# A change to a kernel

A Trainium2 kernel in Tile. Each change is traced through the code before it is run; then its result is given, and at the end why.

## The kernel

This version passes the check below.

~~~python
from contextlib import ExitStack
import concourse.bass as bass
import concourse.tile as tile
from concourse import bass_isa, mybir
from concourse.masks import make_identity
from concourse._compat import with_exitstack
F32 = mybir.dt.float32
I32 = mybir.dt.int32
U32 = mybir.dt.uint32
I16 = mybir.dt.int16
U16 = mybir.dt.uint16
AF = mybir.ActivationFunctionType
ALU = mybir.AluOpType
AX = mybir.AxisListType
PSUM = bass.MemoryType.PSUM
DRAM = bass.MemoryType.DRAM
P = 128
EPS = 1e-5
QMAX = 32767.0
TINY = 1e-12
TWO16 = 65536.0
def bc(ap, axis, n):
    u = ap.unsqueeze(axis)
    shape = list(u.shape)
    shape[axis] = n
    return u.to_broadcast(shape)
@with_exitstack
def tile_xattn_ffn_d2(
    ctx: ExitStack,
    tc: tile.TileContext,
    x,
    cx,
    mask,
    w_gate,
    w_up,
    w_down,
    wq,
    bq,
    wk,
    bk,
    wv,
    bv,
    wo,
    bo,
    gamma,
    beta,
    w1b,
    w2,
    b2,
    wr,
    br,
    out,
):
    nc = tc.nc
    B, S, D = x.shape
    KD = D // P
    H0 = 16
    HD0 = D // H0
    I0 = w_gate.shape[0]
    M0 = I0 // P
    HD1 = 64
    D1 = H0 * HD1
    M1 = D1 // P
    E = b2.shape[0]
    FF = 1024
    MF = FF // P
    NB = (B * S - E) // P + E
    dram = ctx.enter_context(tc.tile_pool(name="dram", bufs=1, space=DRAM))
    x1_d = dram.tile([B, P, D], F32, name="x1_d")
    x2_d = dram.tile([B, P, D], F32, name="x2_d")
    xn_d = dram.tile([B * P, D], F32, name="xn_d")
    ys_d = dram.tile([NB * P, D], F32, name="ys_d")
    const = ctx.enter_context(tc.tile_pool(name="const", bufs=1, side="left"))
    small = ctx.enter_context(tc.tile_pool(name="small", bufs=4, side="left"))
    ident = const.tile([P, P], F32, name="ident")
    make_identity(nc, ident)
    neghalf = const.tile([P, 4], F32, name="neghalf")
    nc.gpsimd.memset(neghalf, -0.5)
    kacc = const.tile([E, D], F32, name="kacc")
    def ln_stats(tiles, n, tag):
        mv = small.tile([P, n, 2], F32, tag=f"mv{tag}", name=f"mv{tag}")
        for i, t in enumerate(tiles):
            st = small.tile([P, 6], F32, tag=f"st{tag}", name=f"st{tag}")
            nc.vector.bn_stats(st, t)
            nc.vector.bn_aggr(mv[:, i, :], st)
        ve = small.tile([P, n], F32, tag=f"ve{tag}", name=f"ve{tag}")
        nc.vector.tensor_scalar_add(ve, mv[:, :, 1], EPS)
        rstd = small.tile([P, n], F32, tag=f"rs{tag}", name=f"rs{tag}")
        nc.gpsimd.tensor_tensor(rstd, ve, neghalf[:, :n], ALU.pow)
        return mv, rstd
    def ln_apply(dst, src, mv, rstd, i):
        nc.vector.tensor_scalar(
            dst, src, mv[:, i, 0:1], rstd[:, i : i + 1], ALU.subtract, ALU.mult
        )
    def global_absmax(parts, name):
        m = const.tile([P, 1], F32, name=f"m_{name}")
        nc.vector.tensor_reduce(m, parts, AX.X, ALU.max)
        g = const.tile([P, 1], F32, name=f"g_{name}")
        nc.gpsimd.partition_all_reduce(g, m, P, bass_isa.ReduceOp.max)
        return g
    def scale_of(g, factor, name):
        s = const.tile([P, 1], F32, name=f"s_{name}")
        nc.vector.tensor_scalar(s, g, factor / QMAX, TINY, ALU.mult, ALU.max)
        i = const.tile([P, 1], F32, name=f"i_{name}")
        nc.vector.reciprocal(i, s)
        return s, i
    xqp = tc.tile_pool(name="xqp", bufs=1, side="right")
    xqT = xqp.__enter__().tile([P, KD, B * P], F32, name="xqT")
    wpool = tc.tile_pool(name="w0", bufs=1, side="left")
    wp = wpool.__enter__()
    wuT = wp.tile([P, KD, I0], F32, name="wuT")
    wgT = wp.tile([P, KD, I0], F32, name="wgT")
    wdT = wp.tile([P, M0, D], F32, name="wdT")
    with (
        tc.tile_pool(name="xn1p", bufs=1, side="left") as xnp,
        tc.tile_pool(name="aload", bufs=2, side="left") as ld,
        tc.tile_pool(name="awork", bufs=2, side="left") as wk_,
        tc.tile_pool(name="a_sc", bufs=2, space=PSUM) as psc,
        tc.tile_pool(name="a_pt", bufs=2, space=PSUM) as ppt,
        tc.tile_pool(name="a_o", bufs=1, space=PSUM) as po,
        tc.tile_pool(name="a_tr", bufs=1, space=PSUM) as ptr,
    ):
        xn1 = xnp.tile([P, B, D], F32, name="xn1")
        amax_x = xnp.tile([P, B], F32, name="amax_x")
        hpc = P // HD0
        bmask = xnp.tile([P, hpc], F32, name="bmask")
        nc.gpsimd.memset(bmask, HD0**-0.5)
        nc.gpsimd.affine_select(
            out=bmask, in_=bmask, pattern=[[-HD0, hpc]], compare_op=ALU.is_ge,
            fill=0.0, base=0, channel_multiplier=1,
        )
        nc.gpsimd.affine_select(
            out=bmask, in_=bmask, pattern=[[HD0, hpc]], compare_op=ALU.is_ge,
            fill=0.0, base=HD0 - 1, channel_multiplier=-1,
        )
        other = xnp.tile([P, E, E], F32, name="other")
        nc.gpsimd.memset(other, 1.0)
        nc.gpsimd.affine_select(
            out=other, in_=other, pattern=[[1, E], [-1, E]], compare_op=ALU.not_equal,
            fill=0.0, base=0, channel_multiplier=0,
        )
        ones8 = xnp.tile([E, E], F32, name="ones8")
        nc.gpsimd.memset(ones8, 1.0)
        groups = B // 4
        def load(g):
            xg = ld.tile([P, 4, D], F32, tag="xg", name="xg")
            nc.sync.dma_start(out=xg, in_=x[4 * g : 4 * g + 4].rearrange("b s d -> s b d"))
            cg = ld.tile([P, 4, D], F32, tag="cg", name="cg")
            nc.sync.dma_start(out=cg, in_=cx[4 * g : 4 * g + 4].rearrange("b s d -> s b d"))
            mg = ld.tile([P, 4, P], I32, tag="mg", name="mg")
            nc.sync.dma_start(out=mg, in_=mask[4 * g : 4 * g + 4].rearrange("b q k -> q b k"))
            return xg, cg, mg
        first = load(0)
        def lpbq(w, dst, name):
            no, ni = w.shape
            a, nb = no // P, ni // 32
            wt = ld.tile([P, a, ni], F32, tag="wt", name=f"wt_{name}")
            nc.scalar.dma_start(out=wt, in_=w.rearrange("(a p) i -> p a i", p=P))
            flat = wt.rearrange("p a (n k) -> p (a n) k", k=32)
            sc = small.tile([P, a * nb], F32, tag="wsc", name=f"wsc_{name}")
            nc.vector.tensor_reduce(sc, flat, AX.X, ALU.max, apply_absolute_value=True)
            nc.vector.tensor_scalar(sc, sc, 1.0 / 7.0, TINY, ALU.mult, ALU.max)
            inv = small.tile([P, a * nb], F32, tag="winv", name=f"winv_{name}")
            nc.vector.reciprocal(inv, sc)
            wi = ld.tile([P, a * nb, 32], I16, tag="wi", name=f"wi_{name}")
            nc.vector.tensor_tensor(wi, flat, bc(inv, 2, 32), ALU.mult)
            nc.vector.tensor_scalar(wi, wi, 7.0, -8.0, ALU.min, ALU.max)
            nc.vector.tensor_tensor(flat, wi, bc(sc, 2, 32), ALU.mult)
            for k in range(ni // P):
                for a0 in range(0, a, 4):
                    n = min(4, a - a0)
                    ps = ppt.tile([P, 4, P], F32, tag="pt", name="ps_w")
                    for i in range(n):
                        nc.tensor.transpose(
                            ps[:, i, :], wt[:, a0 + i, k * P : (k + 1) * P], ident
                        )
                    nc.scalar.copy(
                        dst[:, k, a0 * P : (a0 + n) * P],
                        ps[:, :n, :].rearrange("p i o -> p (i o)"),
                    )
        lpbq(w_up, wuT, "u")
        lpbq(w_gate, wgT, "g")
        lpbq(w_down, wdT, "d")
        b2s = xnp.tile([E, D], F32, name="b2s")
        nc.scalar.dma_start(out=b2s, in_=b2)
        rb1 = xnp.tile([P, E, MF], F32, name="rb1")
        nc.scalar.dma_start(
            out=rb1, in_=w1b.rearrange("(e p) f -> p e f", p=P)[:, :, KD * FF :]
        )
        nc.vector.tensor_scalar_max(rb1, rb1, 0.0)
        ps_k = po.tile([P, 512], F32, tag="o", name="ps_b2")
        nc.tensor.matmul(ps_k[:E, :D], lhsT=ones8, rhs=b2s, start=True, stop=True)
        nc.vector.tensor_copy(kacc, ps_k[:E, :D])
        def unrouted(e):
            w2e = ld.tile([P, MF, D], F32, tag="w2e", name="w2e", bufs=1)
            nc.scalar.dma_start(
                out=w2e, in_=w2[e * P : (e + 1) * P, :].rearrange("p (c d) -> p c d", d=D)
            )
            lt = wk_.tile([P, MF, E], F32, tag="lt", name="lt")
            nc.vector.tensor_tensor(
                lt, bc(rb1[:, e, :], 2, E), bc(other[:, e, :], 1, MF), ALU.mult
            )
            ps = ptr.tile([P, 512], F32, tag="tr", name="ps_r")
            for c in range(MF):
                nc.tensor.matmul(
                    ps[:E, :D], lhsT=lt[:, c, :], rhs=w2e[:, c, :],
                    start=(c == 0), stop=(c == MF - 1),
                )
            nc.vector.tensor_tensor(kacc, ps[:E, :D], kacc, ALU.add)
        loaded = {0: first}
        def pre(b):
            g, i = divmod(b, 4)
            if i == 0:
                xg, cg, mg = loaded.pop(g)
                if g + 1 < groups:
                    loaded[g + 1] = load(g + 1)
                mneg = wk_.tile([P, 4, P], F32, tag="mneg", name="mneg")
                nc.gpsimd.tensor_scalar_mul(mneg, mg, -10000.0)
                mv, rstd = ln_stats([xg[:, n, :] for n in range(4)], 4, "a")
                grp.update(xg=xg, cg=cg, mneg=mneg, mv=mv, rstd=rstd)
            xg, cg = grp["xg"], grp["cg"]
            xn = wk_.tile([P, D], F32, tag="xn", name="xn")
            ln_apply(xn, xg[:, i, :], grp["mv"], grp["rstd"], i)
            tr = ptr.tile([P, 4, P], F32, tag="tr", name="tr")
            for k in range(KD):
                nc.tensor.transpose(tr[:, k, :], xn[:, k * P : (k + 1) * P], ident)
                nc.tensor.transpose(tr[:, 2 + k, :], cg[:, i, k * P : (k + 1) * P], ident)
            qkT = wk_.tile([P, 4, P], F32, tag="qkT", name="qkT")
            nc.vector.tensor_copy(qkT, tr)
            kblk = wk_.tile([P, KD, hpc, P], F32, tag="kblk", name="kblk")
            for k in range(KD):
                nc.gpsimd.tensor_tensor(
                    kblk[:, k], bc(qkT[:, 2 + k, :], 1, hpc), bc(bmask, 2, P), ALU.mult
                )
            sums = small.tile([P, H0], F32, tag="sums", name="sums")
            return dict(
                x=xg[:, i, :], c=cg[:, i, :], mneg=grp["mneg"][:, i, :], qkT=qkT, kblk=kblk,
                sums=sums, pr={},
            )
        def scores(s, k):
            sc_ps = psc.tile([P, hpc, P], F32, tag="sc", name="sc_ps")
            for j in range(0, hpc, 4):
                nc.tensor.matmul(
                    sc_ps[:, j : j + 4, :], lhsT=s["qkT"][:, k, :],
                    rhs=s["kblk"][:, k, j : j + 4, :], start=True, stop=True,
                )
            sc = wk_.tile([P, hpc, P], F32, tag="sc", name="sc")
            nc.vector.tensor_tensor(sc, sc_ps, bc(s["mneg"], 1, hpc), ALU.add)
            nmax = small.tile([P, hpc], F32, tag="nmax", name="nmax")
            nc.vector.tensor_reduce(nmax, sc, AX.X, ALU.max, negate=True)
            pr = wk_.tile([P, hpc, P], F32, tag="pr", name="pr")
            for h in range(hpc):
                hh = k * hpc + h
                nc.scalar.activation(
                    pr[:, h, :], sc[:, h, :], AF.Exp, bias=nmax[:, h : h + 1],
                    accum_out=s["sums"][:, hh : hh + 1],
                )
            s["pr"][k] = pr
        def values(s, k):
            pr = s["pr"].pop(k)
            prT = wk_.tile([P, hpc, P], F32, tag="prT", name="prT")
            for j in range(0, hpc, 4):
                pt = ppt.tile([P, 4, P], F32, tag="pt", name="pt")
                for h in range(4):
                    nc.tensor.transpose(pt[:, h, :], pr[:, j + h, :], ident)
                if j == 0:
                    nc.scalar.copy(prT[:, j : j + 4, :], pt)
                else:
                    nc.vector.tensor_copy(prT[:, j : j + 4, :], pt)
            if k == 0:
                s["o"] = po.tile([P, 512], F32, tag="o", name="o_ps")
            for h in range(hpc):
                cols = slice((k * hpc + h) * HD0, (k * hpc + h + 1) * HD0)
                nc.tensor.matmul(
                    s["o"][:, cols], lhsT=prT[:, h, :], rhs=s["c"][:, cols],
                    start=True, stop=True,
                )
        def finish(s, b):
            rsum = small.tile([P, H0], F32, tag="rsum", name="rsum")
            nc.vector.reciprocal(rsum, s["sums"])
            x1 = wk_.tile([P, D], F32, tag="x1", name="x1")
            nc.vector.tensor_tensor(
                x1.rearrange("p (h d) -> p h d", d=HD0),
                s["o"][:, :D].rearrange("p (h d) -> p h d", d=HD0),
                bc(rsum, 2, HD0), ALU.mult,
            )
            nc.gpsimd.tensor_tensor(x1, x1, s["x"], ALU.add)
            nc.sync.dma_start(out=x1_d[b], in_=x1)
            mv1, rstd1 = ln_stats([x1], 1, "b")
            ln_apply(xn1[:, b, :], x1, mv1, rstd1, 0)
            nc.vector.tensor_reduce(
                amax_x[:, b : b + 1], xn1[:, b, :], AX.X, ALU.max,
                apply_absolute_value=True,
            )
        grp = {}
        states = {0: pre(0)}
        scores(states[0], 0)
        for b in range(B):
            for k in range(KD):
                if k == 0 and b + 1 < B:
                    states[b + 1] = pre(b + 1)
                nb, nk = divmod(b * KD + k + 1, KD)
                if nb < B:
                    scores(states[nb], nk)
                values(states[b], k)
            finish(states.pop(b), b)
            if b % 4 == 3 and b // 4 < E:
                unrouted(b // 4)
        s_x, i_x = scale_of(global_absmax(amax_x, "x"), 1.0, "x")
        for b in range(B):
            q16 = wk_.tile([P, D], I16, tag="q16", name="q16")
            nc.vector.tensor_scalar_mul(q16, xn1[:, b, :], i_x)
            xq = wk_.tile([P, D], F32, tag="xq", name="xq")
            nc.scalar.activation(xq, q16, AF.Copy, scale=s_x)
            pt = ppt.tile([P, 4, P], F32, tag="pt", name="pt_x")
            for k in range(KD):
                nc.tensor.transpose(pt[:, k, :], xq[:, k * P : (k + 1) * P], ident)
            nc.vector.tensor_copy(xqT[:, :, b * P : (b + 1) * P], pt[:, :KD, :])
    TB = 512
    NT = B * P // TB
    with (
        tc.tile_pool(name="u16p", bufs=1, side="left") as up,
        tc.tile_pool(name="r1p", bufs=NT, side="left") as rp,
        tc.tile_pool(name="b_mm", bufs=4, space=PSUM) as pmm,
        tc.tile_pool(name="b_dn", bufs=3, space=PSUM) as pdn,
    ):
        HM = M0 // 2
        amax = {
            n: up.tile([P, NT, 2], F32, name=f"amax_{n}") for n in ("u", "g", "s", "o")
        }
        def absmax(n, t, r):
            for i in range(2):
                nc.vector.tensor_reduce(
                    amax[n][:, t, i : i + 1], r[:, i * HM : (i + 1) * HM, :], AX.XY,
                    ALU.max, apply_absolute_value=True,
                )
        def project(wT, n):
            tiles = []
            for t in range(NT):
                r = rp.tile([P, M0, TB], F32, tag="r1", name="r1")
                for m in range(M0):
                    ps = pmm.tile([P, TB], F32, tag="mm", name="ps_mm")
                    for k in range(KD):
                        nc.tensor.matmul(
                            ps, lhsT=wT[:, k, m * P : (m + 1) * P],
                            rhs=xqT[:, k, t * TB : (t + 1) * TB],
                            start=(k == 0), stop=(k == KD - 1),
                        )
                    nc.scalar.copy(r[:, m, :], ps)
                absmax(n, t, r)
                tiles.append(r)
            return tiles
        def flat(a):
            return a.rearrange("p t i -> p (t i)")
        ups = project(wuT, "u")
        s_u, i_u = scale_of(global_absmax(flat(amax["u"]), "u"), 1.0, "u")
        u16 = []
        for t in range(NT):
            u = up.tile([P, M0, TB], I16, tag=f"u16_{t}", name=f"u16_{t}")
            nc.vector.tensor_scalar_mul(u, ups[t], i_u)
            u16.append(u)
        gates = project(wgT, "g")
        xqp.__exit__(None, None, None)
        s_g, i_g = scale_of(global_absmax(flat(amax["g"]), "g"), 1.0, "g")
        with tc.tile_pool(name="bel", bufs=2, side="right") as el:
            for t in range(NT):
                for i in range(2):
                    r = gates[t][:, i * HM : (i + 1) * HM, :]
                    g16 = el.tile([P, HM, TB], I16, tag="g16", name="g16")
                    nc.vector.tensor_scalar_mul(g16, r, i_g)
                    sig = el.tile([P, HM, TB], F32, tag="sig", name="sig")
                    nc.scalar.activation(sig, g16, AF.Sigmoid, scale=s_g)
                    s16 = el.tile([P, HM, TB], U16, tag="s16", name="s16")
                    nc.vector.tensor_scalar_mul(s16, sig, TWO16)
                    nc.vector.scalar_tensor_tensor(r, g16, s_g, s16, ALU.mult, ALU.mult)
                absmax("s", t, gates[t])
            s_s, i_s = scale_of(global_absmax(flat(amax["s"]), "s"), 1.0 / TWO16, "s")
            k_s = const.tile([P, 1], F32, name="k_s")
            nc.vector.tensor_scalar_mul(k_s, i_s, 1.0 / TWO16)
            for t in range(NT):
                for i in range(2):
                    r = gates[t][:, i * HM : (i + 1) * HM, :]
                    g16 = el.tile([P, HM, TB], I16, tag="g16", name="gs16")
                    nc.vector.tensor_scalar_mul(g16, r, k_s)
                    nc.vector.scalar_tensor_tensor(
                        r, g16, s_s, u16[t][:, i * HM : (i + 1) * HM, :], ALU.mult, ALU.mult
                    )
                absmax("o", t, gates[t])
        g_o = const.tile([P, 1], F32, name="g_ou")
        nc.vector.tensor_tensor(
            g_o, global_absmax(flat(amax["o"]), "o"), s_u, ALU.mult
        )
        s_o, i_o = scale_of(g_o, 1.0, "o")
        k_o = const.tile([P, 1], F32, name="k_o")
        nc.vector.tensor_tensor(k_o, i_o, s_u, ALU.mult)
        with tc.tile_pool(name="bdn", bufs=2, side="right") as dn:
            for t in range(NT):
                for i in range(2):
                    cols = slice(i * 256, (i + 1) * 256)
                    b0 = t * 4 + i * 2
                    x1 = dn.tile([P, 2, D], F32, tag="x1", name="x1r")
                    nc.sync.dma_start(out=x1, in_=x1_d[b0 : b0 + 2].rearrange("b s d -> s b d"))
                    o16 = dn.tile([P, M0, 256], I16, tag="o16", name="o16")
                    nc.vector.tensor_scalar_mul(o16, gates[t][:, :, cols], k_o)
                    oq = dn.tile([P, M0, 256], F32, tag="oq", name="oq")
                    nc.scalar.activation(oq, o16, AF.Copy, scale=s_o)
                    x2 = dn.tile([P, 2, D], F32, tag="x2", name="x2")
                    ps = pdn.tile([P, 2, D], F32, tag="dn", name="ps_dn")
                    for j in range(2):
                        for m in range(M0):
                            nc.tensor.matmul(
                                ps[:, j, :], lhsT=oq[:, m, j * P : (j + 1) * P],
                                rhs=wdT[:, m, :], start=(m == 0), stop=(m == M0 - 1),
                            )
                    nc.vector.tensor_tensor(x2, ps, x1, ALU.add)
                    nc.sync.dma_start(out=x2_d[b0 : b0 + 2].rearrange("b s d -> s b d"), in_=x2)
    wpool.__exit__(None, None, None)
    res = ctx.enter_context(tc.tile_pool(name="res", bufs=1, side="left"))
    x3 = res.tile([P, B, D], F32, name="x3")
    onehot = res.tile([P, B, E], F32, name="onehot")
    iota_i = res.tile([P, P], I32, name="iota_i")
    nc.gpsimd.iota(iota_i, pattern=[[1, P]], base=0, channel_multiplier=0)
    iota = res.tile([P, P], F32, name="iota")
    nc.vector.tensor_copy(iota, iota_i)
    with (
        tc.tile_pool(name="cw", bufs=1, side="left") as cw,
        tc.tile_pool(name="cqkv", bufs=2, side="left") as qkv,
        tc.tile_pool(name="cld", bufs=2, side="left") as ld,
        tc.tile_pool(name="cwork", bufs=2, side="left") as wk_,
        tc.tile_pool(name="c_mm", bufs=2, space=PSUM) as pmm,
        tc.tile_pool(name="c_sc", bufs=1, space=PSUM) as psc,
        tc.tile_pool(name="c_pt", bufs=2, space=PSUM) as ppt,
        tc.tile_pool(name="c_o", bufs=2, space=PSUM) as po,
    ):
        wq_s = cw.tile([P, KD, D1], F32, name="wq_s")
        wk_s = cw.tile([P, KD, D1], F32, name="wk_s")
        wv_s = cw.tile([P, KD, D1], F32, name="wv_s")
        for t_, w_ in ((wq_s, wq), (wk_s, wk), (wv_s, wv)):
            nc.scalar.dma_start(out=t_, in_=w_.rearrange("(k p) n -> p k n", p=P))
        wo_s = cw.tile([P, M1, D], F32, name="wo_s")
        nc.scalar.dma_start(out=wo_s, in_=wo.rearrange("(m p) d -> p m d", p=P))
        wr_s = cw.tile([P, KD, E], F32, name="wr_s")
        nc.scalar.dma_start(out=wr_s, in_=wr.rearrange("(k p) e -> p k e", p=P))
        bqk = cw.tile([P, 2, M1], F32, name="bqk")
        with nc.allow_non_contiguous_dma(reason="biases by partition, 4 KB each"):
            nc.scalar.dma_start(out=bqk[:, 0, :], in_=bq.rearrange("(m p) -> p m", p=P))
            nc.scalar.dma_start(out=bqk[:, 1, :], in_=bk.rearrange("(m p) -> p m", p=P))
        rows = {}
        for n, v in (("bv", bv), ("bo", bo), ("gamma", gamma), ("beta", beta), ("br", br)):
            rows[n] = cw.tile([P, v.shape[0]], F32, name=f"row_{n}")
            nc.scalar.dma_start(out=rows[n], in_=v.partition_broadcast(P))
        G = 2
        TG = G * P
        def load_c(g):
            b0 = g * G
            x2 = ld.tile([P, G, D], F32, tag="x2", name="x2c")
            nc.sync.dma_start(out=x2, in_=x2_d[b0 : b0 + G].rearrange("b s d -> s b d"))
            cg = ld.tile([P, G, D], F32, tag="cg", name="cgc")
            nc.sync.dma_start(out=cg, in_=cx[b0 : b0 + G].rearrange("b s d -> s b d"))
            return x2, cg
        def project_c(g, x2, cg, s):
            r = wk_.tile([P, G, D], F32, tag="r", name="r")
            mv, rstd = ln_stats([x2[:, i, :] for i in range(G)], G, "c")
            for i in range(G):
                ln_apply(r[:, i, :], x2[:, i, :], mv, rstd, i)
            rb = wk_.tile([P, G, D], F32, tag="rb", name="rb")
            nc.gpsimd.tensor_tensor(rb, r, bc(rows["bo"], 1, G), ALU.add)
            rT = wk_.tile([P, KD, TG], F32, tag="rT", name="rT")
            cT = wk_.tile([P, KD, TG], F32, tag="cT", name="cT")
            qT = qkv.tile([P, M1, TG], F32, tag="qT", name="qT")
            kT = qkv.tile([P, M1, TG], F32, tag="kT", name="kT")
            v = qkv.tile([P, G, D1], F32, tag="v", name="v")
            s.update(x2=x2, rb=rb, qT=qT, kT=kT, v=v)
            for src, dst in ((cg, cT), (r, rT)):
                pt = pmm.tile([P, KD, TG], F32, tag="mm", name="pt_c")
                for k in range(KD):
                    for i in range(G):
                        nc.tensor.transpose(
                            pt[:, k, i * P : (i + 1) * P],
                            src[:, i, k * P : (k + 1) * P], ident,
                        )
                nc.vector.tensor_copy(dst, pt)
            yield
            for m in range(M1):
                ps = pmm.tile([P, 2, TG], F32, tag="mm", name="ps_qk")
                for j, (w_, src) in enumerate(((wk_s, cT), (wq_s, rT))):
                    for k in range(KD):
                        nc.tensor.matmul(
                            ps[:, j, :], lhsT=w_[:, k, m * P : (m + 1) * P],
                            rhs=src[:, k, :], start=(k == 0), stop=(k == KD - 1),
                        )
                nc.scalar.activation(
                    kT[:, m, :], ps[:, 0, :], AF.Identity, bias=bqk[:, 1, m : m + 1]
                )
                nc.vector.tensor_scalar(
                    qT[:, m, :], ps[:, 1, :], bqk[:, 0, m : m + 1], HD1**-0.5,
                    ALU.add, ALU.mult,
                )
                yield
            for i in range(G):
                for n in range(0, D1, 512):
                    ps = pmm.tile([P, 512], F32, tag="mm", name="ps_v")
                    for k in range(KD):
                        nc.tensor.matmul(
                            ps, lhsT=cT[:, k, i * P : (i + 1) * P],
                            rhs=wv_s[:, k, n : n + 512],
                            start=(k == 0), stop=(k == KD - 1),
                        )
                    nc.vector.tensor_tensor(
                        v[:, i, n : n + 512], ps, rows["bv"][:, n : n + 512], ALU.add
                    )
                    yield
        def scores_c(s, i, hf, u):
            tok = slice(i * P, (i + 1) * P)
            pr = wk_.tile([P, 8, P], F32, tag="pr", name="pr_c")
            sums = small.tile([P, 8], F32, tag="sumsc", name="sumsc")
            u.update(pr=pr, sums=sums)
            scs = [psc.tile([P, 4, P], F32, tag=f"sc{p}", name=f"sc_c{p}") for p in range(2)]
            for mm in range(4):
                m = hf * 4 + mm
                for par in range(2):
                    half = slice(par * HD1, (par + 1) * HD1)
                    nc.tensor.matmul(
                        scs[par][:, mm, :], lhsT=s["qT"][half, m, tok],
                        rhs=s["kT"][half, m, tok], start=True, stop=True,
                    )
            for par in range(2):
                nmax = small.tile([P, 4], F32, tag="nmaxc", name="nmaxc")
                nc.vector.tensor_reduce(nmax, scs[par], AX.X, ALU.max, negate=True)
                for mm in range(4):
                    h = 2 * mm + par
                    nc.scalar.activation(
                        pr[:, h, :], scs[par][:, mm, :], AF.Exp, bias=nmax[:, mm : mm + 1],
                        accum_out=sums[:, h : h + 1],
                    )
        def transpose_c(u):
            rsum = small.tile([P, 8], F32, tag="rsumc", name="rsumc")
            nc.vector.reciprocal(rsum, u["sums"])
            prT = wk_.tile([P, 8, P], F32, tag="prT", name="prT_c")
            u.update(prT=prT)
            pr = u["pr"]
            for j, eng in ((0, nc.vector), (4, nc.gpsimd)):
                eng.tensor_tensor(
                    pr[:, j : j + 4, :], pr[:, j : j + 4, :], bc(rsum[:, j : j + 4], 2, P),
                    ALU.mult,
                )
            for j in range(0, 8, 4):
                pt = ppt.tile([P, 4, P], F32, tag="pt", name="pt_p")
                for h in range(4):
                    nc.tensor.transpose(pt[:, h, :], pr[:, j + h, :], ident)
                if j == 0:
                    nc.scalar.copy(prT[:, j : j + 4, :], pt)
                else:
                    nc.vector.tensor_copy(prT[:, j : j + 4, :], pt)
        def values_c(s, i, hf, u, oT):
            o_ps = po.tile([P, 4, P], F32, tag="o", name="o_c")
            for mm in range(4):
                for par in range(2):
                    c0 = (hf * 8 + 2 * mm + par) * HD1
                    nc.tensor.matmul(
                        o_ps[par * HD1 : (par + 1) * HD1, mm, :],
                        lhsT=s["v"][:, i, c0 : c0 + HD1], rhs=u["prT"][:, 2 * mm + par, :],
                        start=True, stop=True,
                    )
            nc.scalar.copy(oT[:, hf * 4 : hf * 4 + 4, :], o_ps)
        def finish_c(s, b, oT):
            i = b % G
            y_ps = po.tile([P, 512], F32, tag="o", name="y_ps")
            for m in range(M1):
                nc.tensor.matmul(
                    y_ps[:, :D], lhsT=oT[:, m, :], rhs=wo_s[:, m, :],
                    start=(m == 0), stop=(m == M1 - 1),
                )
            y = wk_.tile([P, D], F32, tag="y", name="y")
            nc.vector.tensor_tensor(y, y_ps[:, :D], s["rb"][:, i, :], ALU.add)
            mv1, rstd1 = ln_stats([y], 1, "d")
            ln_apply(y, y, mv1, rstd1, 0)
            nc.gpsimd.tensor_tensor(y, y, rows["gamma"], ALU.mult)
            nc.gpsimd.tensor_tensor(y, y, rows["beta"], ALU.add)
            nc.gpsimd.tensor_tensor(x3[:, b, :], y, s["x2"][:, i, :], ALU.add)
            xn = wk_.tile([P, D], F32, tag="xn", name="xn_c")
            mv2, rstd2 = ln_stats([x3[:, b, :]], 1, "e")
            ln_apply(xn, x3[:, b, :], mv2, rstd2, 0)
            nc.sync.dma_start(out=xn_d[b * P : (b + 1) * P, :], in_=xn)
            return xn
        def route(b, xn):
            pt = ppt.tile([P, 4, P], F32, tag="pt", name="pt_n")
            for k in range(KD):
                nc.tensor.transpose(pt[:, k, :], xn[:, k * P : (k + 1) * P], ident)
            xnT = wk_.tile([P, KD, P], F32, tag="xnT", name="xnT")
            nc.scalar.copy(xnT, pt[:, :KD, :])
            l_ps = po.tile([P, 512], F32, tag="o", name="l_ps")
            for k in range(KD):
                nc.tensor.matmul(
                    l_ps[:, :E], lhsT=xnT[:, k, :], rhs=wr_s[:, k, :],
                    start=(k == 0), stop=(k == KD - 1),
                )
            lg = small.tile([P, E], F32, tag="lg", name="lg")
            nc.vector.tensor_tensor(lg, l_ps[:, :E], rows["br"], ALU.add)
            top = small.tile([P, 8], F32, tag="top", name="top")
            nc.vector.max(top, lg)
            idx = small.tile([P, 8], U32, tag="idx", name="idx")
            nc.vector.max_index(idx, top, lg)
            idf = small.tile([P, 1], F32, tag="idf", name="idf")
            nc.vector.tensor_copy(idf, idx[:, 0:1])
            nc.vector.tensor_scalar(onehot[:, b, :], iota[:, :E], idf, None, ALU.is_equal)
        NG = B // G
        N = B * 2
        per = (4, 3, 3, 3)
        groups_ = {0: {}}
        for _ in project_c(0, *load_c(0), groups_[0]):
            pass
        ahead = load_c(1)
        units = {0: {}}
        scores_c(groups_[0], 0, 0, units[0])
        oTs, late, steps = {}, {}, iter(())
        for n in range(N):
            b, hf = divmod(n, 2)
            g, i = divmod(b, G)
            if i == 0 and hf == 0 and g + 1 < NG:
                groups_[g + 1] = {}
                steps = project_c(g + 1, *ahead, groups_[g + 1])
                if g + 2 < NG:
                    ahead = load_c(g + 2)
            if hf == 0:
                oTs[b] = wk_.tile([P, M1, P], F32, tag="oT", name="oT")
            transpose_c(units[n])
            if n + 1 < N:
                nb, nhf = divmod(n + 1, 2)
                units[n + 1] = {}
                scores_c(groups_[nb // G], nb % G, nhf, units[n + 1])
            for _ in range(per[2 * i + hf]):
                next(steps, None)
            values_c(groups_[g], i, hf, units.pop(n), oTs[b])
            if n > 0:
                pb, phf = divmod(n - 1, 2)
                if phf == 1:
                    late[pb] = finish_c(groups_[pb // G], pb, oTs.pop(pb))
                elif pb > 0:
                    route(pb - 1, late.pop(pb - 1))
        late[B - 1] = finish_c(groups_[NG - 1], B - 1, oTs.pop(B - 1))
        for b in sorted(late):
            route(b, late[b])
    with (
        tc.tile_pool(name="dr", bufs=1, side="left") as dr,
        tc.tile_pool(name="dw", bufs=2, side="left") as dw,
        tc.tile_pool(name="dwork", bufs=3, side="left") as wk_,
    ):
        slot_i = dr.tile([P, B], I32, name="slot_i")
        tok_i = dr.tile([P, NB], I32, name="tok_i")
        wrow_i = dr.tile([P, NB], I32, name="wrow_i")
        sel = dr.tile([E, NB, P], F32, name="sel")
        with (
            tc.tile_pool(name="rt", bufs=1, side="right") as rt,
            tc.tile_pool(name="rtw", bufs=4, side="right") as rtw,
            tc.tile_pool(name="d_rt", bufs=1, space=PSUM) as prt,
        ):
            ones = rt.tile([P, P], F32, name="ones")
            nc.gpsimd.memset(ones, 1.0)
            below = rt.tile([P, P], F32, name="below")
            nc.gpsimd.affine_select(
                out=below, in_=ones, pattern=[[1, P]], compare_op=ALU.is_gt,
                fill=0.0, base=0, channel_multiplier=-1,
            )
            oh = onehot.rearrange("p b e -> p (b e)")
            cnt_ps = prt.tile([P, B, E], F32, name="cnt_ps")
            nc.tensor.matmul(
                cnt_ps.rearrange("p b e -> p (b e)"), lhsT=ones, rhs=oh, start=True, stop=True
            )
            pre_ps = prt.tile([P, B, E], F32, name="pre_ps")
            nc.tensor.matmul(
                pre_ps.rearrange("p b e -> p (b e)"), lhsT=below, rhs=oh, start=True, stop=True
            )
            cnt = rt.tile([P, E, B], F32, name="cnt")
            nc.vector.tensor_copy(cnt, cnt_ps.rearrange("p b e -> p e b"))
            zero = rt.tile([P, B], F32, name="zero")
            nc.gpsimd.memset(zero, 0.0)
            cum = rt.tile([P, E, B], F32, name="cum")
            for e in range(E):
                nc.vector.tensor_tensor_scan(
                    cum[:, e, :], cnt[:, e, :], zero, 0.0, ALU.add, ALU.add
                )
            nblk = rt.tile([P, E], I32, name="nblk")
            nc.vector.tensor_scalar(
                nblk, cum[:, :, B - 1], 63.5, 1.0 / P, ALU.add, ALU.mult
            )
            nblk_f = rt.tile([P, E], F32, name="nblk_f")
            nc.vector.tensor_copy(nblk_f, nblk)
            endb = rt.tile([P, E], F32, name="endb")
            nc.vector.tensor_tensor_scan(endb, nblk_f, zero[:, :E], 0.0, ALU.add, ALU.add)
            base = rt.tile([P, E], F32, name="base")
            nc.vector.tensor_tensor(base, endb, nblk_f, ALU.subtract)
            nc.vector.tensor_scalar_mul(base, base, float(P))
            off = rt.tile([P, E, B], F32, name="off")
            nc.vector.tensor_tensor(off, cum, cnt, ALU.subtract)
            nc.vector.tensor_tensor(off, off, bc(base, 2, B), ALU.add)
            pos = rt.tile([P, B, E], F32, name="pos")
            nc.vector.tensor_tensor(
                pos, pre_ps, off.rearrange("p e b -> p b e"), ALU.add
            )
            nc.vector.tensor_tensor(pos, pos, onehot, ALU.mult)
            slot = rt.tile([P, B], F32, name="slot")
            nc.vector.tensor_reduce(slot, pos, AX.X, ALU.add)
            nc.vector.tensor_copy(slot_i, slot)
            sd_i = rt.tile([P, B], I32, name="sd_i")
            nc.vector.tensor_single_scalar(sd_i, slot_i, 7, ALU.arith_shift_right)
            sd = rt.tile([P, B], F32, name="sd")
            nc.vector.tensor_copy(sd, sd_i)
            sm_i = rt.tile([P, B], I32, name="sm_i")
            nc.vector.tensor_single_scalar(sm_i, slot_i, P - 1, ALU.bitwise_and)
            sm = rt.tile([P, B], F32, name="sm")
            nc.vector.tensor_copy(sm, sm_i)
            tid_i = rt.tile([P, B], I32, name="tid_i")
            nc.gpsimd.iota(tid_i, pattern=[[P, B]], base=0, channel_multiplier=1)
            tid = rt.tile([P, B], F32, name="tid")
            nc.vector.tensor_copy(tid, tid_i)
            tok_ps = prt.tile([P, NB], F32, name="tok_ps")
            for b in range(B):
                at = rtw.tile([P, P], F32, tag="at", name="at")
                nc.vector.tensor_scalar(at, iota, sm[:, b : b + 1], None, ALU.is_equal)
                ids = rtw.tile([P, NB], F32, tag="ids", name="ids")
                nc.vector.tensor_scalar(
                    ids, iota[:, :NB], sd[:, b : b + 1], tid[:, b : b + 1],
                    ALU.is_equal, ALU.mult,
                )
                nc.tensor.matmul(tok_ps, lhsT=at, rhs=ids, start=(b == 0), stop=(b == B - 1))
            nc.vector.tensor_copy(tok_i, tok_ps)
            ge = rt.tile([P, NB, E], F32, name="ge")
            nc.vector.tensor_tensor(
                ge, bc(iota[:, :NB], 2, E), bc(endb, 1, NB), ALU.is_ge
            )
            eb = rt.tile([P, NB], F32, name="eb")
            nc.vector.tensor_reduce(eb, ge, AX.X, ALU.add)
            nc.vector.tensor_scalar_min(eb, eb, float(E - 1))
            pid_i = rt.tile([P, 1], I32, name="pid_i")
            nc.gpsimd.iota(pid_i, pattern=[[0, 1]], base=0, channel_multiplier=1)
            pid = rt.tile([P, 1], F32, name="pid")
            nc.vector.tensor_copy(pid, pid_i)
            nc.vector.tensor_scalar(wrow_i, eb, float(P), pid, ALU.mult, ALU.add)
            nc.vector.tensor_scalar(
                sel, bc(eb[:E, :], 2, P), pid[:E, :], None, ALU.is_equal
            )
        def gather(dst, table, idx):
            nc.gpsimd.indirect_dma_start(
                out=dst, out_offset=None, in_=table,
                in_offset=bass.IndirectOffsetOnAxis(ap=idx, axis=0),
            )
        with (
            tc.tile_pool(name="d_tr", bufs=1, space=PSUM) as ptr,
            tc.tile_pool(name="d_h", bufs=2, space=PSUM) as ph,
            tc.tile_pool(name="d_y", bufs=2, space=PSUM) as py,
        ):
            W1N = w1b.shape[1]
            for j in range(NB):
                xb = wk_.tile([P, D], F32, tag="xb", name="xb")
                gather(xb, xn_d, tok_i[:, j : j + 1])
                w1t = dw.tile([P, W1N], F32, tag="w1t", name="w1t")
                gather(w1t, w1b, wrow_i[:, j : j + 1])
                w2t = dw.tile([P, MF, D], F32, tag="w2t", name="w2t")
                gather(w2t.rearrange("p c d -> p (c d)"), w2, wrow_i[:, j : j + 1])
                tr = ptr.tile([P, KD, P], F32, tag="tr", name="tr_d")
                for k in range(KD):
                    nc.tensor.transpose(tr[:, k, :], xb[:, k * P : (k + 1) * P], ident)
                xbT = wk_.tile([P, KD, P], F32, tag="xbT", name="xbT")
                nc.vector.tensor_copy(xbT, tr)
                hT = wk_.tile([P, MF, P], F32, tag="hT", name="hT")
                for q in range(2):
                    h_ps = ph.tile([P, 4, P], F32, tag="h", name="h_ps")
                    for c4 in range(4):
                        c = q * 4 + c4
                        for k in range(KD):
                            nc.tensor.matmul(
                                h_ps[:, c4, :],
                                lhsT=w1t[:, k * FF + c * P : k * FF + (c + 1) * P],
                                rhs=xbT[:, k, :], start=(k == 0), stop=(k == KD - 1),
                            )
                    for c4 in range(4):
                        c = q * 4 + c4
                        b1c = w1t[:, KD * FF + c : KD * FF + c + 1]
                        if q == 0:
                            nc.scalar.activation(
                                hT[:, c, :], h_ps[:, c4, :], AF.Relu, bias=b1c
                            )
                        else:
                            nc.vector.tensor_scalar(
                                hT[:, c, :], h_ps[:, c4, :], b1c, 0.0, ALU.add, ALU.max
                            )
                y_ps = py.tile([P, 512], F32, tag="y", name="y_d")
                for c in range(MF):
                    nc.tensor.matmul(
                        y_ps[:, :D], lhsT=hT[:, c, :], rhs=w2t[:, c, :],
                        start=(c == 0), stop=False,
                    )
                nc.tensor.matmul(
                    y_ps[:, :D], lhsT=sel[:, j, :], rhs=kacc, start=False, stop=True
                )
                yb = wk_.tile([P, D], F32, tag="yb", name="yb")
                nc.vector.tensor_copy(yb, y_ps[:, :D])
                nc.sync.dma_start(out=ys_d[j * P : (j + 1) * P, :], in_=yb)
        for b in range(B):
            yt = wk_.tile([P, D], F32, tag="yt", name="yt", bufs=6)
            gather(yt, ys_d, slot_i[:, b : b + 1])
            nc.vector.tensor_tensor(yt, yt, x3[:, b, :], ALU.add)
            nc.sync.dma_start(out=out[b], in_=yt)
_INS = [
    "x", "ctx_1024", "mask_BxSxS2_ik1",
    "L0_ffn_w_gate", "L0_ffn_w_up", "L0_ffn_w_down",
    "L1_xattn_Wq", "L1_xattn_bq", "L1_xattn_Wk", "L1_xattn_bk",
    "L1_xattn_Wv", "L1_xattn_bv", "L1_xattn_Wo", "L1_xattn_bo",
    "L1_xattn_ln_gamma", "L1_xattn_ln_beta",
    "W1b1", "W2", "L1_ffn_b2", "L1_ffn_Wr", "L1_ffn_br",
]
def _arrays(inputs):
    import numpy as np
    a = {k: np.ascontiguousarray(v) for k, v in inputs.items()}
    w1, b1, w2 = a.pop("L1_ffn_W1"), a.pop("L1_ffn_b1"), a.pop("L1_ffn_W2")
    e, d, h = w1.shape
    a["W1b1"] = np.concatenate(
        [
            w1.reshape(e, d // P, P, h).transpose(0, 2, 1, 3).reshape(e * P, d // P * h),
            b1.reshape(e, h // P, P).transpose(0, 2, 1).reshape(e * P, h // P),
        ],
        axis=1,
    )
    a["W2"] = np.ascontiguousarray(
        w2.reshape(e, h // P, P, d).transpose(0, 2, 1, 3).reshape(e * P, h // P * d)
    )
    return a
def kernel(**inputs):
    import concourse.bacc as _bacc
    from concourse.bass_utils import run_bass_kernel_spmd as _run
    nc = _bacc.Bacc("TRN2", target_bir_lowering=False, num_devices=1)
    given = _arrays(inputs)
    arrays, args = {}, []
    for name in _INS:
        a = given[name]
        arrays[f"in_{name}_dram"] = a
        args.append(
            nc.dram_tensor(
                f"in_{name}_dram", a.shape, mybir.dt.from_np(a.dtype), kind="ExternalInput"
            ).ap()
        )
    shape = given["x"].shape
    args.append(nc.dram_tensor("out_0_dram", shape, F32, kind="ExternalOutput").ap())
    with tile.TileContext(nc) as tc:
        tile_xattn_ffn_d2(tc, *args)
    r = _run(nc, [arrays], core_ids=[0])
    return r.results[0]["out_0_dram"]
~~~

## The check

Each version is built for the chip and then run in the instruction-level simulator with its race detector on. The run must end, and the outputs must be finite and agree with the reference within bounds. A version can fail by a data race, a semaphore race, a deadlock, NaN or inf, wrong values, a read of memory that it has not written, or a refusal by the build. The simulator fills memory that was never written with NaN and refuses most reads of bytes that still belong to an earlier tile. Tile gives a tile its slot at its first write; tiles of one tag take their slots in the order in which the code first writes them, while other ready work may be reordered; a deadlock over slots is found when the kernel is built. The race detector takes semaphore waits and drains, with what follows from them, as order. Queue order serves between TensorE's matmuls and transposes, except in the row-tile case below; on another engine it does not order a compute instruction's write after an earlier compute instruction's read, whatever the distance. It also counts as data races, when nothing orders them, two engines on one PSUM bank and 32-partition quadrant, reads included; two matmuls from different row tiles of one tiling mode into one bank and quadrant; and two Pool instructions in which different Q7 cores both read or both write the same 16 partitions, the cores being counted from each operand's start partition. A wait on an engine's compute instruction covers its earlier compute instructions. Most reads of SBUF or PSUM bytes last written under another tensor's name are refused, padding included.

## Change 1, to the kernel above

~~~diff
--- before.py
+++ after.py
@@ -533,17 +533,19 @@
                         pr[:, h, :], scs[par][:, mm, :], AF.Exp, bias=nmax[:, mm : mm + 1],
                         accum_out=sums[:, h : h + 1],
                     )
-        def transpose_c(u):
+        def normal_c(u):
             rsum = small.tile([P, 8], F32, tag="rsumc", name="rsumc")
             nc.vector.reciprocal(rsum, u["sums"])
-            prT = wk_.tile([P, 8, P], F32, tag="prT", name="prT_c")
-            u.update(prT=prT)
             pr = u["pr"]
             for j, eng in ((0, nc.vector), (4, nc.gpsimd)):
                 eng.tensor_tensor(
                     pr[:, j : j + 4, :], pr[:, j : j + 4, :], bc(rsum[:, j : j + 4], 2, P),
                     ALU.mult,
                 )
+        def transpose_c(u):
+            pr = u["pr"]
+            prT = wk_.tile([P, 8, P], F32, tag="prT", name="prT_c")
+            u.update(prT=prT)
             for j in range(0, 8, 4):
                 pt = ppt.tile([P, 4, P], F32, tag="pt", name="pt_p")
                 for h in range(4):
@@ -606,41 +608,48 @@
             nc.vector.tensor_scalar(onehot[:, b, :], iota[:, :E], idf, None, ALU.is_equal)
         NG = B // G
         N = B * 2
-        per = (4, 3, 3, 3)
+        fill = ((1, 1, 2), (1, 1, 1), (1, 1, 1), (1, 1, 1))
         groups_ = {0: {}}
-        for _ in project_c(0, *load_c(0), groups_[0]):
-            pass
-        ahead = load_c(1)
-        units = {0: {}}
-        scores_c(groups_[0], 0, 0, units[0])
-        oTs, late, steps = {}, {}, iter(())
-        for n in range(N):
-            b, hf = divmod(n, 2)
-            g, i = divmod(b, G)
-            if i == 0 and hf == 0 and g + 1 < NG:
-                groups_[g + 1] = {}
-                steps = project_c(g + 1, *ahead, groups_[g + 1])
-                if g + 2 < NG:
-                    ahead = load_c(g + 2)
-            if hf == 0:
-                oTs[b] = wk_.tile([P, M1, P], F32, tag="oT", name="oT")
-            transpose_c(units[n])
-            if n + 1 < N:
-                nb, nhf = divmod(n + 1, 2)
-                units[n + 1] = {}
-                scores_c(groups_[nb // G], nb % G, nhf, units[n + 1])
-            for _ in range(per[2 * i + hf]):
-                next(steps, None)
-            values_c(groups_[g], i, hf, units.pop(n), oTs[b])
-            if n > 0:
-                pb, phf = divmod(n - 1, 2)
-                if phf == 1:
-                    late[pb] = finish_c(groups_[pb // G], pb, oTs.pop(pb))
-                elif pb > 0:
-                    route(pb - 1, late.pop(pb - 1))
-        late[B - 1] = finish_c(groups_[NG - 1], B - 1, oTs.pop(B - 1))
-        for b in sorted(late):
-            route(b, late[b])
+        with tc.manual_schedule(engines={mybir.EngineType.PE}):
+            for _ in project_c(0, *load_c(0), groups_[0]):
+                pass
+            ahead = load_c(1)
+            units = {0: {}}
+            scores_c(groups_[0], 0, 0, units[0])
+            oTs, late, steps = {}, {}, iter(())
+            for n in range(N):
+                b, hf = divmod(n, 2)
+                g, i = divmod(b, G)
+                f = fill[2 * i + hf]
+                if i == 0 and hf == 0 and g + 1 < NG:
+                    groups_[g + 1] = {}
+                    steps = project_c(g + 1, *ahead, groups_[g + 1])
+                    if g + 2 < NG:
+                        ahead = load_c(g + 2)
+                if hf == 0:
+                    oTs[b] = wk_.tile([P, M1, P], F32, tag="oT", name="oT")
+                if n + 1 < N:
+                    nb, nhf = divmod(n + 1, 2)
+                    units[n + 1] = {}
+                    scores_c(groups_[nb // G], nb % G, nhf, units[n + 1])
+                normal_c(units[n])
+                for _ in range(f[0]):
+                    next(steps, None)
+                transpose_c(units[n])
+                for _ in range(f[1]):
+                    next(steps, None)
+                values_c(groups_[g], i, hf, units.pop(n), oTs[b])
+                for _ in range(f[2]):
+                    next(steps, None)
+                if n > 0:
+                    pb, phf = divmod(n - 1, 2)
+                    if phf == 1:
+                        late[pb] = finish_c(groups_[pb // G], pb, oTs.pop(pb))
+                    elif pb > 0:
+                        route(pb - 1, late.pop(pb - 1))
+            late[B - 1] = finish_c(groups_[NG - 1], B - 1, oTs.pop(B - 1))
+            for b in sorted(late):
+                route(b, late[b])
     with (
         tc.tile_pool(name="dr", bufs=1, side="left") as dr,
         tc.tile_pool(name="dw", bufs=2, side="left") as dw,
~~~

### Trace

**Step 1. The diff, in its order.**
- `transpose_c` is split. `normal_c(u)` takes `rsum` (pool `small`, tag `rsumc`), the reciprocal, and the two in-place multiplies of `pr`. `transpose_c(u)` keeps `prT` (tag `prT`), the `pt` tiles in `ppt`, and the copies.
- `per = (4, 3, 3, 3)` becomes `fill = ((1, 1, 2), (1, 1, 1), (1, 1, 1), (1, 1, 1))`.
- The whole attention loop goes inside `tc.manual_schedule(engines={mybir.EngineType.PE})`.
- In each trip, `scores_c` of unit n+1 is now written before `normal_c`/`transpose_c` of unit n, and projection steps are spread over three places.
- No shapes, pool sizes or explicit semaphores change. The PSUM banks are c_mm 2, c_sc 2 tags × 1, c_pt 2 and c_o 2, 8 in all, as before.

**Step 2. The split of `transpose_c`.** `normal_c` reads `u["sums"]` and `u["pr"]`, set by `u.update(pr=pr, sums=sums)` in `scores_c` one trip earlier (before the loop for unit 0). `transpose_c` reads `u["pr"]`, and `values_c` reads `u["prT"]`, set by `u.update(prT=prT)`. Each name has its writer before its reader. The operands of the multiplies are unchanged: SBUF on VectorE and on GpSimd, none in PSUM. The two halves `pr[:, 0:4]` and `pr[:, 4:8]` are disjoint.

**Step 3. Projection step count.** `project_c` yields once after the transposes, M1 = 8 times for q/k, and G × (1024/512) = 4 times for v: 13. `fill` sums to 4+3+3+3 = 13. Each group's steps therefore run over its predecessor's four units. The 13th `next` reaches the last yield, after the last `v` write. The first scores of group g+1 are written at n = 4g+3, before that trip's three `next` calls. By then 4+3+3 = 10 steps have run, covering the transposes and all eight m (9 steps). `qT` and `kT` are complete. `v` completes at the end of n = 4g+3 and is first read by `values_c` at n = 4g+4.

**Step 4. What the manual schedule fixes.** The name and the `engines` argument say that PE instructions keep the order in which the code writes them, while other engines stay scheduled. The body of `manual_schedule` is not printed. Under that reading, every slot that a PE instruction needs must be released without help from a later PE instruction. Each rotating tag has to be tested.

**Step 5. Does the new scores/transposes order lock `pr`, `sc0` or `sc1`?** At n, scores(n+1) write `sc0`/`sc1` (bufs=1). Those slots are freed by the Exp activations of unit n, which wait on scores(n), its `nmax` and the `pr` slot. `pr(n+1)` takes the slot of `pr(n-1)`, whose last readers are the transposes of n-1, earlier on PE. At n = 0, `pr(1)` takes the second slot free. `prT(n)` takes the slot of `prT(n-2)`, read by values(n-2). No cycle here.

**Step 6. `oT`, PSUM and `qkv` tags.** `oT(b+1)` is the second slot beside `oT(b)`. `oT(b+2)` is first written in values_c at n = 2b+4, and finish_c(b) is written at n = 2b+2. The `o` tag takes o_c, y_ps and l_ps in order, each evacuated by ScalarE or VectorE with no later PE work. `pt` and `mm` behave likewise. For `kT`/`qT`, group g+2 writes from n = 4g+4, and the last scores of group g are at n = 4g+2. For `v`, group g+2 writes at n = 4g+6 or later, and the last values of group g are at n = 4g+3. All these are freed by earlier PE work.

**Step 7. The `x2` tag of pool `cld`, bufs=2.** Writers: `load_c(0)` and `load_c(1)` before the loop take both slots. `ahead = load_c(g + 2)` at n = 0 gives the third tile, `x2(2)`, which must take the slot of `x2(0)`. Who reads `x2(0)` last? `s.update(x2=x2, ...)` keeps it, and `finish_c` reads it: `nc.gpsimd.tensor_tensor(x3[:, b, :], y, s["x2"][:, i, :], ALU.add)`. Group 0 covers b = 0 and 1. finish_c(1) is written when `pb, phf = divmod(n - 1, 2)` gives (1, 1), so at n = 4, at the very end of that trip.

**Step 8. Who needs `x2(2)`, and when on PE?** At n = 4: b = 2, hf = 0, g = 1, i = 0, so `steps = project_c(2, *ahead, groups_[2])`, with `ahead` the pair loaded at n = 0. The write order in trip 4 is then:
1. scores_c(unit 5), PE.
2. normal_c(4).
3. f[0] = 1: the first `next(steps)`. It runs `ln_stats` on `x2(2)`, `ln_apply` into `r(2)`, then the PE transposes of `cg` and of `r`: `nc.tensor.transpose(pt[:, k, ...], src[:, i, ...], ident)`.
4. transpose_c(4), values_c(4), more steps.
5. finish_c(1): matmuls into `y_ps`, then `y`, then the Pool add that reads `x2(0)`.

**Step 9. Is it a cycle?** The PE transposes of `r(2)` wait for `ln_apply` on `x2(2)`; that waits for its DMA; the DMA waits for the slot of `x2(0)`; that release waits for the Pool add of finish_c(1), which waits for `y`, hence for the `y_ps` matmuls. Those matmuls stand after the `r(2)` transposes in PE order. The cycle closes. Could the other slot serve? It holds `x2(1)`, read by finish_c(2) and finish_c(3) at n = 6 and 8, later still. In the kernel before the change the written order was the same, but PE was not pinned, so ready `y_ps` matmuls could overtake the `r(2)` transposes.

**Step 10. Does this trip happen?** It needs `g + 2 < NG` at g = 0, that is NG ≥ 3, B ≥ 6. `unrouted` must cover all E experts with `b // 4 < E`, so B ≥ 4E ≥ 8 for more than one expert, and NG ≥ 4. The exact B is not printed, but this bound suffices.

**Step 11. The neighbouring tag `rb`.** `rb(2)` also waits for finish_c(1), through `s["rb"]`. No PE transpose reads it, so it alone would not lock PE. `cg(2)` replaces `cg(0)`, read only by the group 0 transposes, which is harmless.

**Step 12. Weighing.** Data flow, step counts and PSUM use hold. The `x2` rotation with PE pinned gives a circular wait at trip 4 on any schedule of the other engines. The remaining doubt is the unprinted meaning of `manual_schedule`. The forecast is a slot deadlock, likely found while the kernel is built.

Verdict before the run: it deadlocks (chance of passing: 7 in 100).

### Result

The version deadlocked.

~~~text
DeadlockException: Deadlock detected!
Tile x2c_5388 (needed by I-5389, InstDMACopy from kernel.py::457) is waiting for a slot of tag 'x2' of pool 'cld' (bufs=2); all of that tag's slots are held by x2c_5251, x2c_5360.
Tile cgc_6590 (needed by I-6591, InstDMACopy from kernel.py::459) is waiting for a slot of tag 'cg' of pool 'cld' (bufs=2); all of that tag's slots are held by cgc_5756, cgc_6173.
If the tiles on a line above must be live at the same time, raise bufs= for their tag or give some of them another tag.
  line 854, in kernel: with tile.TileContext(nc) as tc:
~~~

## Trying a fix

Steps 7 to 9 found it: x2c_5388, likely group 2's tile, waits for the two slots of `cld` tag `x2`, held by x2c_5251 and x2c_5360. The cgc_6590 line likely follows from the stalled PE. The repair tried here supplies a third `x2` slot.

~~~diff
--- before.py
+++ after.py
@@ -454,5 +454,5 @@
         def load_c(g):
             b0 = g * G
-            x2 = ld.tile([P, G, D], F32, tag="x2", name="x2c")
+            x2 = ld.tile([P, G, D], F32, tag="x2", name="x2c", bufs=3)
             nc.sync.dma_start(out=x2, in_=x2_d[b0 : b0 + G].rearrange("b s d -> s b d"))
             cg = ld.tile([P, G, D], F32, tag="cg", name="cgc")
~~~

With three slots `x2(2)` needs no release, and `x2(g+3)` is first needed on PE at n = 4g+8, after `finish_c(2g+1)` at n = 4g+4 has freed `x2(g)`. `cg` is then released by transposes that stand earlier on PE. The extra slot costs 2 KiB per partition at D = 256, which should fit. The remaining risk is a second fault in the pinned order that the deadlock hid, such as a race; the other rotations look sound. Chance of passing: 86 in 100.

The patched version passed the check.

The run confirms that a third `x2` slot removes the deadlock and that no hidden second fault shows; the patched version was not run on a chip. The patch cures the fault for the check and adds no order. The pinned PE order stays whole; the price is one more slot, 2 KiB per partition. Writing `finish_c` before the trip's first `next(steps, None)` would be another place, at the cost of part of the new order.

## Why change 1 failed

A slot must not wait for work that a pinned engine has behind the first work needing that slot's new tile. The rule follows from the `x2` rotation in the code, read with `tc.manual_schedule(engines={mybir.EngineType.PE})`, and the deadlock bears that reading out; the body of `manual_schedule` is not printed. Before the change the `r(2)` transposes were also written ahead of the `y_ps` matmuls of `finish_c(1)`, but PE was not pinned, so those matmuls could go first.

On a chip. The build stops while the instructions are being ordered, so no program exists and nothing reaches a chip.

The trace in hindsight. Steps 7 to 9 decided it, and they hold. Step 4 rested on the unprinted body of `manual_schedule`, and step 10 on an unprinted B. The message fits both: the deadlock shows the pinned order, and the ids on the `cg` line, evenly 417 apart, likely belong to the loads of groups 3, 4 and 5, so NG is likely at least 6. The pass of the patched version supports steps 6 and 11, that `oT`, `qkv`, PSUM and `rb` close no cycle of their own. The trace did not foresee the message's second line, on `cg`.

To carry over. When a change pins one engine to written order, take each rotating tag and check that the last reader of the tile being replaced does not depend on work of that engine written after the first work that needs the new tile. Follow long-lived readers, such as a residual kept in a dict, to the trip in which they are written.
